# Masked embedding-bag sums over 32 tables, by counting and by gathering

A Trainium2 kernel in raw Bass, and a series of changes to it. Each change is traced through the code, then its result is given.

The first 15 features are pooled by counting: the vector engine builds one-hot operands, the tensor engine multiplies them into PSUM counts, the scalar engine saves these to `counts[h]`, and the tensor engine multiplies the counts by the table, cut into three bf16 parts. The other 17 features are pooled by gathering: bags are sorted by length into 68 tiles, GpSimd gathers table rows into four buffers that serve five slots, and the vector engine adds them. In each trip of its feature loop the vector engine interleaves one-hots with `add_rows`, `read_sums`, `clean_gathered` and `clean_pooled`, while the scalar engine interleaves `save_counts` with `refill`. SP loads the tables and stores `pooled`. Counting semaphores such as `onehots_ready`, `counted`, `counts_saved`, `added` and `buffer_zeroed` order the engines, and the preparation scratch lies in `counts[1]` until counting needs it.

## The reference

~~~python
import numpy as np
import jax
import jax.numpy as jnp
def _softmax(x, axis=-1):
    return jax.nn.softmax(x, axis=axis)
def _gelu(x):
    return jax.nn.gelu(x, approximate=True)
def _silu(x):
    return jax.nn.silu(x)
def _sigmoid(x):
    return jax.nn.sigmoid(x)
def _layernorm(x, axis=-1, eps=1e-05):
    m = jnp.mean(x, axis=axis, keepdims=True)
    v = jnp.var(x, axis=axis, keepdims=True)
    return (x - m) / jnp.sqrt(v + eps)
def _scatter_add(tgt, idx, src, axis=0):
    return tgt.at[idx].add(src)
def _segment_sum(src, seg, n):
    return jax.ops.segment_sum(src, seg, n)
kernel_name = 'mk_rec_standalone_d1_rec_r8_12985b'
def setup_inputs(seed: int=0):
    np.random.seed(seed)
    _w = jnp.asarray
    def _rec_inputs():
        import jax
        import jax.numpy as jnp
        _rk = jax.random.key(seed)
        r_ids = jax.random.randint(jax.random.fold_in(_rk, 1), (512, 32, 20), 0, 12500, jnp.int32)
        r_lengths = jax.random.randint(jax.random.fold_in(_rk, 2), (512, 32), 0, 21, jnp.int32)
        return (r_ids, r_lengths)
    r_ids, r_lengths = _rec_inputs()
    def _L0_rec_setup():
        import jax, jax.numpy as jnp
        import numpy as np
        B, F, V, L, E = (512, 32, 12500, 20, 64)
        key = jax.random.key(seed)
        k1, k2, k3 = jax.random.split(key, 3)
        ids = jax.random.randint(k1, (B, F, L), 0, V, dtype=jnp.int64)
        lengths = jax.random.randint(k2, (B, F), 0, L + 1, dtype=jnp.int64)
        tables = jax.random.normal(k3, (F, V, E), dtype=jnp.float32) * 0.02
        return {'ids': ids, 'lengths': lengths, 'tables': tables}
    _L0_rec_all = _L0_rec_setup()
    _L0_rec_in = {k: v for k, v in _L0_rec_all.items() if k in ('tables',)}
    del _L0_rec_all
    return {'r_ids': r_ids, 'r_lengths': r_lengths, 'L0_rec_tables': _L0_rec_in['tables']}
def reference(r_ids, r_lengths, L0_rec_tables):
    import jax
    import jax.numpy as jnp
    def _L0_rec_ref(ids, lengths, tables):
        import jax, jax.numpy as jnp
        import numpy as np
        B, F, V, L, E = (512, 32, 12500, 20, 64)
        F_, V_, E_ = tables.shape
        Bq, _, L_ = ids.shape
        flat = tables.reshape(F_ * V_, E_)
        offs = jnp.arange(F_, dtype=ids.dtype)[None, :, None] * V_
        emb = flat[ids + offs]
        mask = (jnp.arange(L_) < lengths[..., None]).astype(emb.dtype)
        pooled = jnp.einsum('bfle,bfl->bfe', emb, mask)
        out = pooled.reshape(Bq, F_ * E_)
        return jnp.nan_to_num(out)
    y = _L0_rec_ref(r_ids, r_lengths, L0_rec_tables)
    return y
_drawn_inputs = setup_inputs
def setup_inputs(seed=0):
    import zlib
    import numpy as np
    out = dict(_drawn_inputs(seed))
    spreads = {}
    factors = {}
    for name, (base, spread) in spreads.items():
        noise = np.random.default_rng([zlib.crc32(name.encode()), seed]).standard_normal(out[name].shape)
        drawn = base * np.exp(spread * noise) if base else spread * noise
        out[name] = jnp.asarray(drawn.astype(out[name].dtype))
    for name, factor in factors.items():
        out[name] = (out[name] * factor).astype(out[name].dtype)
    return out
~~~

## The kernel

This version passes the check below.

~~~python
from contextlib import ExitStack
import concourse.bass as bass
from concourse import mybir
P = 128
M = 15
TRIO = 3
GROUP = 2 * TRIO
SETS = 3
PARTS = 3
CHUNKS = 7
PER_CHUNK = 6
LAG = 3
SLOW = 2
BUFFERS = 4
FIFTH = (0, 2, 1, 3, 4)
UP = (True, True, False, False, True)
BUFFER = (0, 1, 0, 2, 3)
SLOTS = len(BUFFER)
BEGIN = 2
EARLY = 1
NEXT = ((2, 0), (1, 1), (0, 1), (3, 1), (4, 1))
SKIP = 1 << 22
DMA_SCRATCH = 15 * 1024
FMAX = 3.4028234663852886e38
MAGIC = 12582912.0
ALU = mybir.AluOpType
ACT = mybir.ActivationFunctionType
F32 = mybir.dt.float32
F16 = mybir.dt.float16
BF16 = mybir.dt.bfloat16
I32 = mybir.dt.int32
U8 = mybir.dt.uint8
AX_X = mybir.AxisListType.X
def geometry(B, V):
    J = -(-V // P)
    HALF = B // 2
    return J, HALF, 1 + CHUNKS * PER_CHUNK
def build_embedding_bag(nc, ids, lengths, tables, lookup_ids, lookup_lengths, lookup_place, ramps, triangle,
                        out_counted, out_gathered):
    B, F, L = ids.shape
    _, V, E = tables.shape
    J, HALF, GROUPS = geometry(B, V)
    G = F - M
    BLOCKS = B // P
    TILES = BLOCKS * G
    RANKS = TILES * P
    RECORD = L + 1
    WIDE = J * TRIO
    JC = J // CHUNKS
    CE = JC * E
    PADDED = GROUPS * GROUP
    N = M * 2 * GROUPS
    FULL, EXTRA = TILES // SLOTS, TILES % SLOTS
    TAKES = [FULL + (1 if k < EXTRA else 0) for k in range(SLOTS)]
    by_fifth = sorted(range(SLOTS), key=lambda k: FIFTH[k])
    FIRST = [sum(TAKES[m] for m in by_fifth[:FIFTH[k]]) for k in range(SLOTS)]
    COLUMN = [sum(TAKES[:k]) for k in range(SLOTS)]
    assert 0 < EXTRA and EXTRA >= EARLY and M - 2 <= FULL <= M and J % CHUNKS == 0 and PADDED >= HALF
    assert TRIO * L <= 64 and WIDE <= 512 and HALF == 2 * P and 2 * PARTS * E <= 512
    assert (M - 1) * V + J * P <= F * V and F * V + SKIP < 1 << 24
    table_rows = tables.rearrange("f v e -> (f v) e")
    sorted_records = nc.dram_tensor("sorted_records", (RANKS, RECORD), I32, kind="Internal").ap()
    counted_rows = out_counted.rearrange("(m p) n -> p m n", p=P)
    with ExitStack() as ctx:
        def sb(name, shape, dt):
            return ctx.enter_context(nc.sbuf_tensor(name, shape, dt))
        def psum(name, shape, dt):
            return ctx.enter_context(nc.psum_tensor(name, shape, dt))
        def sem(name):
            return ctx.enter_context(nc.semaphore(name))
        counts = [sb(f"counts{h}", [P, J, PADDED], BF16) for h in range(2)]
        table = sb("table", [P, PARTS, J * E], F32)
        onehot_p = sb("onehot_p", [P, PER_CHUNK // 2 + 1, P, 2], BF16)
        onehot_j = sb("onehot_j", [P, PER_CHUNK + 1, WIDE], BF16)
        ramp = sb("ramp", [P, 2 * P + WIDE], F16)
        place = sb("place", [P, 2], F32)
        p_of = sb("p_of", [P, N], U8)
        p_now = sb("p_now", [P, 2, GROUPS], F16)
        j_of = sb("j_of", [P, N], F16)
        pooled = sb("pooled", [P, BLOCKS * E], F32)
        row_now = sb("row_now", [P, BUFFERS, RECORD], I32)
        rows = sb("rows", [P, BUFFERS, L * E], F32)
        summed = sb("summed", [P, SLOTS * E], F32)
        place_summed = sb("place_summed", [P, SLOTS], I32)
        gathered = sb("gathered", [P, SLOTS * E], F32)
        place_now = sb("place_now", [P, SLOTS], I32)
        depth = sb("depth", [P, TILES], I32)
        arrival = sb("arrival", [P, TILES], I32)
        zero = sb("zero", [P, 1], F32)
        is_nan = sb("is_nan", [P, max(BLOCKS, SLOTS) * E], U8)
        rank = summed[:].bitcast(I32)[:, 0:TILES]
        FIRST_COLUMNS = slice(0, 2 * GROUPS)
        OTHER_COLUMNS = slice(2 * GROUPS, N)
        scratch = counts[1][:].rearrange("p a b -> p (a b)").bitcast(I32)
        at = [0]
        def piece(n, dt=I32):
            at[0] += n
            v = scratch[:, at[0] - n:at[0]]
            return v if dt == I32 else v.bitcast(dt)
        look_id, look_len = piece(N), piece(N)
        work_a, work_b = piece(N, F32), piece(N, F32)
        id_tile = piece(TILES * L).rearrange("p (k n) -> p k n", k=BLOCKS)
        len_tile = piece(TILES)
        first_row = piece(G * L).rearrange("p (f l) -> p f l", l=L)
        position = piece(G * L).rearrange("p (f l) -> p f l", l=L)
        masked = piece(G * L).rearrange("p (f l) -> p f l", l=L)
        value = piece(L + 1)
        last_rank = piece(TILES)
        length = piece(TILES, F32)
        has = piece((L + 1) * TILES, F32)
        until = piece((L + 1) * TILES, F32)
        before = piece(L + 1, F32)
        shift = piece(L + 1, F32)
        below = piece(L + 1, F32)
        rank_f, depth_f, arrival_f = piece(TILES, F32), piece(TILES, F32), piece(TILES, F32)
        halves = piece(P + L + 1).bitcast(F16)
        tri, has_sum, before_h = halves[:, 0:2 * P], halves[:, 2 * P:2 * P + L + 1], halves[:, 2 * P + L + 1:2 * (P + L + 1)]
        record_words = rows[:].rearrange("p s n -> p (s n)").bitcast(I32)[:, (BUFFERS * L * E - TILES * RECORD):]
        records = record_words.rearrange("p (t w) -> p t w", w=RECORD)
        pairs = [psum(f"pairs{s}", [P, 2, 512], F32) for s in range(SETS)]
        sums = [psum(f"sums{h}", [P, 512], F32) for h in range(2)]
        ramps_in = sem("ramps_in")
        first_lookups_in = sem("first_lookups_in")
        other_lookups_in = sem("other_lookups_in")
        gather_ids_in = sem("gather_ids_in")
        iotas_done = sem("iotas_done")
        prepared = sem("prepared")
        table_in = [sem(f"table_in{c}") for c in range(CHUNKS)]
        table_landed = sem("table_landed")
        rest_done = sem("rest_done")
        parts_ready = sem("parts_ready")
        table_used = sem("table_used")
        onehots_ready = sem("onehots_ready")
        counted = sem("counted")
        counts_saved = sem("counts_saved")
        sums_done = sem("sums_done")
        sums_read = sem("sums_read")
        p_now_ready = sem("p_now_ready")
        clean_step = sem("clean_step")
        waited = sem("waited")
        pooled_ready = sem("pooled_ready")
        pooled_stored = sem("pooled_stored")
        pooled_free = sem("pooled_free")
        lengths_in = sem("lengths_in")
        length_counts = sem("length_counts")
        ranked = sem("ranked")
        records_ready = sem("records_ready")
        records_out = sem("records_out")
        rows_zeroed = sem("rows_zeroed")
        records_gone = sem("records_gone")
        first_rows_in = sem("first_rows_in")
        depths_ready = sem("depths_ready")
        buffer_zeroed = [sem(f"buffer_zeroed{s}") for s in range(SLOTS)]
        row_now_in = [sem(f"row_now_in{s}") for s in range(SLOTS)]
        gathered_free = sem("gathered_free")
        fill_begun = sem("fill_begun")
        rows_in = [sem(f"rows_in{s}") for s in range(SLOTS)]
        added = sem("added")
        gathered_ready = sem("gathered_ready")
        gathered_stored = sem("gathered_stored")
        def group(f, h, c, i):
            return f * (2 * GROUPS) + c * PER_CHUNK + (h * GROUPS + i + 1)
        def buffer_p(i):
            return (0, 0) if i < 0 else (1 + i // 2, i % 2)
        def pair(h, i):
            return pairs[(h + i + 1) % SETS]
        def tile(b, k):
            return FIRST[k] + b if UP[k] else FIRST[k] + TAKES[k] - 1 - b
        def first_in_buffer(k):
            return BUFFER.index(BUFFER[k]) == k
        def known(n, below):
            return isinstance(n, int) and n < below
        block = ctx.enter_context(nc.Block())
        @block.sync
        def _(sp):
            sp.dma_start(look_id[:, FIRST_COLUMNS], lookup_ids[:, FIRST_COLUMNS]).then_inc(first_lookups_in, 16)
            sp.dma_start(look_len[:, FIRST_COLUMNS], lookup_lengths[:, FIRST_COLUMNS]).then_inc(first_lookups_in, 16)
            sp.dma_start(place[:], lookup_place).then_inc(ramps_in, 16)
            sp.dma_start(ramp[:], ramps).then_inc(ramps_in, 16)
            sp.dma_start(look_id[:, OTHER_COLUMNS], lookup_ids[:, OTHER_COLUMNS]).then_inc(other_lookups_in, 16)
            sp.dma_start(look_len[:, OTHER_COLUMNS], lookup_lengths[:, OTHER_COLUMNS]).then_inc(other_lookups_in, 16)
            sp.sem_inc(pooled_free, 1)
            def load(f, c):
                src = table_rows[bass.ds(f * V, J * P), :].rearrange("(p j) e -> p (j e)", j=J)
                sp.dma_start(table[:, 0, c * CE:(c + 1) * CE], src[:, c * CE:(c + 1) * CE]).then_inc(table_in[c], 16)
            def report(f, c):
                sp.wait_ge(table_in[c], f * 16 + 16)
                sp.sem_inc(table_landed, 1)
            def store(f):
                sp.wait_ge(pooled_ready, f + 1)
                sp.dma_start(counted_rows[:, :, bass.ds(f * E, E)],
                             pooled[:].rearrange("p (m e) -> p m e", e=E)).then_inc(pooled_stored, 16)
                sp.wait_ge(pooled_stored, f * 16 + 16)
                sp.sem_inc(pooled_free, 1)
            for c in range(CHUNKS):
                load(0, c)
            for c in range(CHUNKS):
                report(0, c)
            with sp.Fori(1, M) as f:
                for c in range(CHUNKS):
                    if c < CHUNKS - 1:
                        sp.wait_ge(table_used, (f - 1) * (CHUNKS - 1) + (c + 1))
                    else:
                        sp.wait_ge(sums_done, 2 * f)
                    load(f, c)
                    if c:
                        report(f, c - 1)
                report(f, CHUNKS - 1)
                store(f - 1)
            store(M - 1)
        @block.gpsimd
        def _(pool):
            for out, pattern, base, by in (
                (value, [[1, L + 1]], 0, 0),
                (first_row, [[V, G], [0, L]], M * V, 0),
                (position, [[0, G], [1, L]], 0, 0),
                (records[:, :, L], [[P, TILES]], 0, 1),
            ) + tuple(
                (last_rank[:, COLUMN[k]:COLUMN[k] + TAKES[k]], [[P if UP[k] else -P, TAKES[k]]], tile(0, k) * P + P - 1, 0)
                for k in range(SLOTS)
            ):
                nc.gpsimd.iota(out, pattern=pattern, base=base, channel_multiplier=by).then_inc(iotas_done, 1)
            last_row = pool.to_reg(F * V - 1)
            pool.sem_inc(gathered_free, 1)
            room = BUFFERS * L * E - TILES * RECORD
            all_rows = rows[:].rearrange("p s n -> p (s n)")
            nc.gpsimd.memset(all_rows[:, 0:room], 0.0).then_inc(rows_zeroed, 1)
            pool.wait_ge(records_ready, 1)
            for t in range(TILES):
                nc.gpsimd.indirect_dma_start(
                    out=sorted_records, out_offset=bass.IndirectOffsetOnAxis(ap=rank[:, t:t + 1], axis=0),
                    in_=records[:, t, :], in_offset=None).then_inc(records_out, 16)
            pool.wait_ge(records_out, 16 * TILES)
            for k in range(SLOTS):
                if first_in_buffer(k):
                    nc.gpsimd.dma_start(row_now[:, BUFFER[k], :],
                                        sorted_records[tile(0, k) * P:(tile(0, k) + 1) * P, :]).then_inc(first_rows_in, 16)
            nc.gpsimd.memset(record_words, 0).then_inc(records_gone, 1)
            pool.wait_ge(records_gone, 1)
            pool.wait_ge(rows_zeroed, 1)
            for k in range(SLOTS):
                if first_in_buffer(k):
                    pool.sem_inc(buffer_zeroed[k], 1)
            pool.wait_ge(depths_ready, 1)
            pool.wait_ge(first_rows_in, 16 * BUFFERS)
            def gather(b, k):
                pool.wait_ge(buffer_zeroed[k], b + 1)
                refills = b if first_in_buffer(k) else b + 1
                if not known(refills, 1):
                    pool.wait_ge(row_now_in[k], refills * 16)
                pool.sem_inc(fill_begun, 1)
                n = pool.value_load(depth[0:1, bass.ds(b + COLUMN[k], 1)], min_val=1, max_val=L)
                with ExitStack() as deeper:
                    for l in range(L):
                        if l:
                            deeper.enter_context(pool.If(n > l))
                        nc.gpsimd.indirect_dma_start(
                            out=rows[:, BUFFER[k], l * E:(l + 1) * E], out_offset=None, in_=table_rows,
                            in_offset=bass.IndirectOffsetOnAxis(ap=row_now[:, BUFFER[k], l:l + 1], axis=0),
                            bounds_check=last_row, oob_is_err=False).then_inc(rows_in[k], 16)
            def put(b, slots):
                pool.wait_ge(gathered_ready, b + 1)
                pool.sem_inc(fill_begun, 1)
                for k in range(slots):
                    nc.gpsimd.indirect_dma_start(
                        out=out_gathered, out_offset=bass.IndirectOffsetOnAxis(ap=place_now[:, k:k + 1], axis=0),
                        in_=gathered[:, k * E:(k + 1) * E], in_offset=None).then_inc(gathered_stored, 16)
            def free_gathered(b):
                pool.wait_ge(gathered_stored, (b + 1) * (16 * SLOTS))
                pool.sem_inc(gathered_free, 1)
            def batch(b, slots, first=False):
                for k in range(slots):
                    if k == 2 and not first:
                        put(b - 1, SLOTS)
                    if k == 4 and not first:
                        free_gathered(b - 1)
                    gather(b, k)
                if not first and slots < 3:
                    put(b - 1, SLOTS)
                if not first and slots < SLOTS:
                    free_gathered(b - 1)
            batch(0, SLOTS, first=True)
            with pool.Fori(1, FULL) as b:
                batch(b, SLOTS)
            batch(FULL, EXTRA)
            put(FULL, EXTRA)
            pool.wait_ge(gathered_stored, 16 * TILES)
        @block.scalar
        def _(act):
            act.dma_start(len_tile.rearrange("p (k f) -> p k f", k=BLOCKS),
                          lengths[:, M:F].rearrange("(k p) f -> p k f", p=P)).then_inc(lengths_in, 16)
            act.dma_start(tri, triangle).then_inc(lengths_in, 16)
            act.dma_start(id_tile, ids[:, M:F, :].rearrange("(k p) f l -> p k (f l)", p=P)).then_inc(gather_ids_in, 16)
            def save_counts(f, h, c, i):
                g = PER_CHUNK * c + (i + 1)
                act.wait_ge(counted, group(f, h, c, i) + 1)
                dst = counts[h][:, :, bass.ds(g * GROUP, GROUP)].rearrange("p j (t b) -> p t j b", t=2)
                src = pair(h, i)[:, :, 0:WIDE].rearrange("p t (j b) -> p t j b", b=TRIO)
                nc.scalar.activation(dst, src, ACT.Copy).then_inc(counts_saved, 1)
            def refill(b, k):
                act.wait_ge(added, b * SLOTS + (k + 1))
                n, later = NEXT[k]
                act.dma_start(row_now[:, BUFFER[k], :],
                              sorted_records[bass.ds(tile(b + later, n) * P, P), :]).then_inc(row_now_in[n], 16)
                nc.scalar.activation(rows[:, BUFFER[k], :], zero[:].to_broadcast([P, L * E]),
                                     ACT.Copy).then_inc(buffer_zeroed[n], 1)
            def feature(f):
                for h in range(2):
                    save_counts(f, h, 0, -1)
                    turns = (((0, 2, 2, (1,)), (2, 4, 2, (2,)), (4, CHUNKS, 2, ())),
                             ((0, 1, 2, (3,)), (1, 6, 2, (4,)), (6, CHUNKS, 1, (0,))))[h]
                    if h == 1 and isinstance(f, int) and f == 1:
                        turns = (0, BEGIN + 1, 1, (0,)), (BEGIN + 1, CHUNKS, 1, ())
                    for lo, hi, back, slots in turns:
                        with act.Fori(lo, hi) as c:
                            for i in range(PER_CHUNK):
                                save_counts(f, h, c, i)
                        for k in slots:
                            if not isinstance(f, int) or refilled(f - back, k):
                                refill(f - back, k)
            def refilled(b, k):
                n, later = NEXT[k]
                return 0 <= b < TAKES[k] and b + later < TAKES[n]
            for f in range(2):
                feature(f)
            with act.Fori(2, FULL) as f:
                feature(f)
            for f in range(FULL, M):
                feature(f)
            for b in range(M - 2, FULL + 1):
                for k in range(SLOTS):
                    if (b > M - 2 or k > 0) and refilled(b, k):
                        refill(b, k)
        @block.tensor
        def _(pe):
            def count(f, h, c, i):
                n = group(f, h, c, i)
                pe.wait_ge(onehots_ready, n + 1)
                free = n - (SETS - 2 if h == 0 and c == 0 and i < 1 else SETS - 1)
                if not known(free, 1):
                    pe.wait_ge(counts_saved, free)
                k, x = buffer_p(i)
                for t in range(2):
                    last = nc.tensor.matmul(pair(h, i)[:, t, 0:WIDE], onehot_p[64 * t:64 * t + 64, k, :, x],
                                            onehot_j[64 * t:64 * t + 64, i + 1, :], start=True, stop=True)
                last.then_inc(counted, 1)
            parts = table[:].bitcast(BF16).rearrange("p t (j e x) -> p t j e x", e=E, x=2)
            def multiply(h, j0, j1):
                for j in range(j0, j1):
                    for k in range(HALF // P):
                        last = nc.tensor.matmul(sums[h][:, k * PARTS * E:(k + 1) * PARTS * E],
                                                counts[h][:, j, k * P:(k + 1) * P], parts[:, :, j, :, 1],
                                                start=(j == 0 and k == 0), stop=(j == J - 1), skip_group_check=True)
                if j1 == J:
                    last.then_inc(sums_done, 1)
                elif h == 1 and j1 % JC == 0:
                    last.then_inc(table_used, 1)
            def phase(f, h, with_counts=True, with_products=True):
                if with_counts:
                    count(f, h, 0, -1)
                if with_products:
                    pe.wait_ge(counts_saved, group(f, h, 0, -1))
                    free = 2 * f + (h - 1)
                    if not known(free, 1):
                        pe.wait_ge(sums_read, free)
                for c in range(CHUNKS):
                    for i in range(PER_CHUNK):
                        if with_counts:
                            count(f, h, c, i)
                        if with_products:
                            if h == 1 and i == 0:
                                pe.wait_ge(parts_ready, f * CHUNKS + (c + 1))
                            multiply(1 - h, c * JC + i * JC // PER_CHUNK, c * JC + (i + 1) * JC // PER_CHUNK)
                    if c == 0 and not with_products:
                        rank_lengths()
            def rank_lengths():
                pe.wait_ge(length_counts, 1)
                nc.tensor.matmul(sums[0][:, 0:L + 1], tri[:, 0:P], has_sum, start=True, stop=False)
                nc.tensor.matmul(sums[0][:, 0:L + 1], tri[:, P:2 * P], before_h, start=False, stop=True)
                nc.tensor.matmul(sums[1][:, 0:L + 1], tri[:, P:2 * P], before_h, start=True, stop=True).then_inc(ranked, 1)
            phase(0, 0, with_products=False)
            phase(0, 1)
            with pe.Fori(1, M) as f:
                for h in range(2):
                    phase(f, h)
            phase(M, 0, with_counts=False)
        @block.vector
        def _(dve):
            done = [0]
            def step(ins):
                done[0] += 1
                ins.then_inc(prepared, 1)
                dve.wait_ge(prepared, done[0])
            def rows_of_block(k):
                idx = records[:, k * G:(k + 1) * G, 0:L]
                lens = len_tile[:, k * G:(k + 1) * G].unsqueeze(2).to_broadcast([P, G, L])
                nc.vector.tensor_tensor(masked, position, lens, ALU.is_ge)
                step(nc.vector.tensor_tensor(idx, id_tile[:, k, :].rearrange("p (f l) -> p f l", l=L), first_row, ALU.add))
                step(nc.vector.scalar_tensor_tensor(out=idx, in0=masked, scalar=float(SKIP), in1=idx,
                                                    op0=ALU.mult, op1=ALU.add))
            def by_value(x):
                return x.rearrange("p (v t) -> p v t", t=TILES)
            def over_tiles(x):
                return x.unsqueeze(2).to_broadcast([P, L + 1, TILES])
            def count_lengths():
                step(nc.vector.tensor_scalar(length, len_tile, 0.0, float(L), ALU.max, ALU.min))
                step(nc.vector.tensor_tensor(by_value(has), length.unsqueeze(1).to_broadcast([P, L + 1, TILES]),
                                             over_tiles(value), ALU.is_equal))
                step(nc.vector.tensor_tensor_scan(until, has, has, 0.0, ALU.add, ALU.max))
                ends = by_value(until)[:, :, TILES - 1]
                nc.vector.memset(before[:, 0:1], 0.0)
                step(nc.vector.tensor_copy(before[:, 1:L + 1], ends[:, 0:L]))
                nc.vector.tensor_copy(before_h, before)
                nc.vector.tensor_tensor(has_sum, ends, before, ALU.subtract).then_inc(length_counts, 1)
            def rank_bags():
                dve.wait_ge(ranked, 1)
                step(nc.vector.scalar_tensor_tensor(out=shift, in0=sums[0][:, 0:L + 1], scalar=-1.0, in1=before,
                                                    op0=ALU.add, op1=ALU.subtract))
                nc.vector.tensor_copy(below, sums[1][:, 0:L + 1])
                step(nc.vector.tensor_tensor(by_value(until), by_value(until), over_tiles(shift), ALU.add))
                step(nc.vector.tensor_tensor(until, until, has, ALU.mult))
                step(nc.vector.tensor_reduce(out=rank_f, in_=until.rearrange("p (v t) -> p t v", t=TILES),
                                             axis=AX_X, op=ALU.add))
                nc.vector.tensor_copy(rank, rank_f).then_inc(records_ready, 1)
            def find_depths():
                fits = has[:, 0:TILES * L].rearrange("p (t l) -> p t l", l=L)
                step(nc.vector.tensor_tensor(fits, below[:, 1:L + 1].unsqueeze(1).to_broadcast([P, TILES, L]),
                                             last_rank.unsqueeze(2).to_broadcast([P, TILES, L]), ALU.is_le))
                step(nc.vector.tensor_reduce(out=depth_f, in_=fits, axis=AX_X, op=ALU.add))
                step(nc.vector.tensor_scalar(depth_f, depth_f, 1.0, None, ALU.max))
                for k in range(SLOTS):
                    mine = slice(COLUMN[k], COLUMN[k] + TAKES[k])
                    nc.vector.tensor_tensor_scan(arrival_f[:, mine], depth_f[:, mine], depth_f[:, mine], 0.0, ALU.add, ALU.max)
                step(nc.vector.tensor_copy(depth[:], depth_f))
                step(nc.vector.tensor_scalar(arrival[:], arrival_f, 16.0, None, ALU.mult))
                dve.sem_inc(depths_ready, 1)
            def columns_of_lookups(part):
                a, b = work_a[:, part], work_b[:, part]
                step(nc.vector.tensor_scalar(a, look_id[:, part], 1.0 / J, 0.5 / J - 0.5, ALU.mult, ALU.add))
                step(nc.vector.tensor_scalar(b, a, MAGIC, MAGIC, ALU.add, ALU.subtract))
                nc.vector.tensor_copy(p_of[:, part], b)
                step(nc.vector.scalar_tensor_tensor(out=a, in0=b, scalar=-float(J), in1=look_id[:, part],
                                                    op0=ALU.mult, op1=ALU.add))
                step(nc.vector.tensor_scalar(b, a, float(TRIO), place[:, 1:2], ALU.mult, ALU.add))
                step(nc.vector.scalar_tensor_tensor(out=j_of[:, part], in0=look_len[:, part], scalar=place[:, 0:1], in1=b,
                                                    op0=ALU.is_gt, op1=ALU.mult))
            def between(c):
                if c == 0:
                    dve.wait_ge(iotas_done, 4 + SLOTS)
                    dve.wait_ge(lengths_in, 32)
                    count_lengths()
                elif c <= 2:
                    if c == 1:
                        dve.wait_ge(gather_ids_in, 16)
                    for k in range((c - 1) * BLOCKS // 2, c * BLOCKS // 2):
                        rows_of_block(k)
                elif c == 3:
                    rank_bags()
                elif c == 5:
                    dve.wait_ge(other_lookups_in, 32)
                    columns_of_lookups(OTHER_COLUMNS)
                elif c == 6:
                    find_depths()
            ramp_twice = ramp[:, 0:2 * P].rearrange("p (n x) -> p n x", x=2)
            def onehots(f, h, c, i):
                n = group(f, h, c, i)
                free = n - (PER_CHUNK - 2) if i % 2 == 0 else n - (PER_CHUNK - 1)
                if not known(free, 1):
                    dve.wait_ge(counted, free)
                k, x = buffer_p(i)
                if i < 0:
                    nc.vector.tensor_scalar(onehot_p[:, k, :, x], ramp_twice[:, :, 0], p_of[:, bass.ds(n, 1)], None,
                                            ALU.is_equal)
                elif x == 0:
                    mine = p_now[:, h, bass.ds(c * PER_CHUNK + (i + 1), 2)]
                    nc.vector.tensor_tensor(onehot_p[:, k, :, :], ramp_twice,
                                            mine.unsqueeze(1).to_broadcast([P, P, 2]), ALU.is_equal)
                nc.vector.tensor_scalar(onehot_j[:, i + 1, :], ramp[:, 2 * P:], j_of[:, bass.ds(n, 1)], None,
                                        ALU.is_equal).then_inc(onehots_ready, 1)
            def start_half(f, h):
                nc.vector.tensor_copy(p_now[:, h, :], p_of[:, bass.ds(group(f, h, 0, -1), GROUPS)]).then_inc(p_now_ready, 1)
                onehots(f, h, 0, -1)
                dve.wait_ge(p_now_ready, 2 * f + (h + 1))
                dve.sem_inc(waited, 1)
            def upper_halves(t):
                return table[:, t, :].bitcast(BF16).rearrange("p (n x) -> p n x", x=2)[:, :, 1]
            def cut_rest(f, c, part, parts, k):
                sl = bass.ds(c * CE + part * CE // parts, CE // parts)
                if part == 0:
                    dve.wait_ge(table_landed, f * CHUNKS + c + 1)
                nc.vector.tensor_tensor(table[:, 1, sl], table[:, 0, sl], upper_halves(0)[:, sl],
                                        ALU.subtract).then_inc(rest_done, 1)
            def cut_low(f, c, part, parts, k):
                sl = bass.ds(c * CE + part * CE // parts, CE // parts)
                dve.wait_ge(rest_done, f * (CHUNKS + SLOW) + k + 1)
                cut = nc.vector.tensor_tensor(table[:, 2, sl], table[:, 1, sl], upper_halves(1)[:, sl], ALU.subtract)
                if part == parts - 1:
                    cut.then_inc(parts_ready, 1)
            def nan_to_num(y, x, k):
                w = x.shape[1]
                nc.vector.tensor_tensor(is_nan[:, 0:w], x, x, ALU.not_equal).then_inc(clean_step, 1)
                nc.vector.tensor_scalar(y, x, FMAX, -FMAX, ALU.min, ALU.max).then_inc(clean_step, 1)
                dve.wait_ge(clean_step, k * 2 + 2)
                dve.sem_inc(waited, 1)
                return nc.vector.copy_predicated(y, is_nan[:, 0:w], zero[:].to_broadcast([P, w]))
            def read_sums(f, h):
                dve.wait_ge(sums_done, 2 * f + (h + 1))
                if h == 0:
                    dve.wait_ge(pooled_free, f + 1)
                nc.vector.tensor_reduce(
                    out=pooled[:, 2 * h * E:2 * (h + 1) * E].rearrange("p (k e) -> p k e", e=E),
                    in_=sums[h][:, 0:2 * PARTS * E].rearrange("p (k t e) -> p k e t", t=PARTS, e=E),
                    axis=AX_X, op=ALU.add).then_inc(sums_read, 1)
            def clean_pooled(f, uses):
                dve.wait_ge(sums_read, 2 * f + 3)
                nan_to_num(pooled[:], pooled[:], uses).then_inc(pooled_ready, 1)
            def add_rows(b, k):
                rows_then = dve.value_load(arrival[0:1, bass.ds(b + COLUMN[k], 1)], min_val=16, max_val=16 * L * (FULL + 1))
                dve.wait_ge(rows_in[k], rows_then)
                nc.vector.tensor_reduce(out=summed[:, k * E:(k + 1) * E],
                                        in_=rows[:, BUFFER[k], :].rearrange("p (l e) -> p e l", e=E),
                                        axis=AX_X, op=ALU.add)
                nc.vector.tensor_copy(place_summed[:, k:k + 1], row_now[:, BUFFER[k], L:L + 1]).then_inc(added, 1)
            def clean_gathered(b, slots, uses):
                dve.wait_ge(added, b * SLOTS + slots)
                dve.wait_ge(gathered_free, b + 1)
                nc.vector.tensor_copy(place_now[:, 0:slots], place_summed[:, 0:slots])
                nan_to_num(gathered[:, 0:slots * E], summed[:, 0:slots * E], uses).then_inc(gathered_ready, 1)
            def chunk(f, h, c, *cut):
                for i in range(PER_CHUNK):
                    onehots(f, h, c, i)
                    if cut and i == 1:
                        cut_rest(f, *cut)
                    if cut and i == 4:
                        cut_low(f, *cut)
            def feature(f):
                served = not known(f, 2)
                start_half(f, 0)
                chunk(f, 0, 0)
                if served:
                    add_rows(f - 2, 1)
                with dve.Fori(1, LAG) as c:
                    chunk(f, 0, c)
                read_sums(f - 1, 0)
                if served:
                    add_rows(f - 2, 2)
                with dve.Fori(0, SLOW) as c:
                    chunk(f, 0, c * 2 + LAG, c, 0, 2, c * 2)
                    chunk(f, 0, c * 2 + (LAG + 1), c, 1, 2, c * 2 + 1)
                if served:
                    add_rows(f - 2, 3)
                second_half(f)
            def second_half(f):
                served = not known(f, 2)
                start_half(f, 1)
                very_first = isinstance(f, int) and f == 1
                for lo, hi in ((0, BEGIN), (BEGIN, CHUNKS - SLOW)) if very_first else ((0, CHUNKS - SLOW),):
                    with dve.Fori(lo, hi) as c:
                        chunk(f, 1, c, c + SLOW, 0, 1, c + 2 * SLOW)
                    if very_first and hi == BEGIN:
                        add_rows(0, 0)
                if served:
                    add_rows(f - 2, 4)
                if not known(f, 1):
                    read_sums(f - 1, 1)
                chunk(f, 1, CHUNKS - 2)
                if served:
                    clean_gathered(f - 2, SLOTS, uses_before(f))
                if served:
                    add_rows(f - 1, 0)
                chunk(f, 1, CHUNKS - 1)
                if not known(f, 1):
                    if served:
                        dve.wait_ge(gathered_ready, f - 1)
                    clean_pooled(f - 1, uses_before(f) + 1 if served else 0)
            def uses_before(f):
                return 2 * f - 3
            def first_half_of_all():
                start_half(0, 0)
                for c in range(CHUNKS):
                    if c < LAG:
                        chunk(0, 0, c)
                    else:
                        k = c - LAG
                        chunk(0, 0, c, k // 2, k % 2, 2, k)
                    between(c)
            nc.vector.memset(zero[:], 0.0)
            dve.sem_inc(sums_read, 1)
            dve.wait_ge(ramps_in, 32)
            dve.wait_ge(first_lookups_in, 32)
            columns_of_lookups(FIRST_COLUMNS)
            first_half_of_all()
            second_half(0)
            feature(1)
            with dve.Fori(2, M) as f:
                feature(f)
            uses = uses_before(M)
            for b in range(M - 2, FULL + 1):
                slots = SLOTS if b < FULL else EXTRA
                for k in range(EARLY if b == M - 2 else 0, slots):
                    add_rows(b, k)
                clean_gathered(b, slots, uses)
                uses += 1
            for h in range(2):
                read_sums(M - 1, h)
            clean_pooled(M - 1, uses)
def kernel(r_ids, r_lengths, L0_rec_tables):
    import numpy as np
    import concourse.bacc as bacc
    from concourse.bass_utils import run_bass_kernel_spmd
    ids, lengths, tables = (np.ascontiguousarray(a) for a in (r_ids, r_lengths, L0_rec_tables))
    B, F, L = ids.shape
    _, V, E = tables.shape
    J, HALF, GROUPS = geometry(B, V)
    TILES = B // P * (F - M)
    def by_group(a):
        padded = np.zeros((2, GROUPS * GROUP, M, L), a.dtype)
        padded[:, :HALF] = a.reshape(2, HALF, M, L)
        there = np.zeros((2, 64, M, 2, GROUPS), a.dtype)
        there[:, :TRIO * L] = padded.reshape(2, GROUPS, 2, TRIO, M, L).transpose(2, 3, 5, 4, 0, 1).reshape(
            2, TRIO * L, M, 2, GROUPS)
        return there.reshape(P, M * 2 * GROUPS)
    place = np.zeros((2, 64, 2), np.float32)
    place[:, :, 0] = 1 << 20
    place[:, :TRIO * L, 0] = np.arange(TRIO * L) % L
    place[:, :TRIO * L, 1] = 1 + np.arange(TRIO * L) // L
    ramps = np.concatenate([np.arange(2 * P) // 2, 1 + np.arange(J * TRIO)]).astype(np.float16)
    arrays = {
        "ids": ids,
        "lengths": lengths,
        "tables": tables,
        "lookup_ids": by_group(ids[:, :M]),
        "lookup_lengths": by_group(np.broadcast_to(lengths[:, :M, None], (B, M, L))),
        "lookup_place": place.reshape(P, 2),
        "ramps": np.tile(ramps, (P, 1)),
        "triangle": np.concatenate([np.triu(np.ones((P, P)), 1), np.ones((P, P))], axis=1).astype(np.float16),
    }
    nc = bacc.Bacc("TRN2", target_bir_lowering=False, num_devices=1, dynamic_dma_scratch_size=DMA_SCRATCH)
    args = [nc.dram_tensor(n, a.shape, mybir.dt.from_np(a.dtype), kind="ExternalInput").ap()
            for n, a in arrays.items()]
    args.append(nc.dram_tensor("out_counted", (B, M * E), F32, kind="ExternalOutput").ap())
    args.append(nc.dram_tensor("out_gathered", (TILES * P, E), F32, kind="ExternalOutput").ap())
    build_embedding_bag(nc, *args)
    got = run_bass_kernel_spmd(nc, [arrays], core_ids=[0]).results[0]
    tiles = got["out_gathered"].reshape(B // P, F - M, P, E).transpose(0, 2, 1, 3).reshape(B, (F - M) * E)
    return np.concatenate([got["out_counted"], tiles], axis=1)
~~~

## The check

Each version is built for the chip and then run in the instruction-level simulator with its race detector on. The run must end, and the outputs must be finite and agree with the reference within bounds. A version can fail by a data race (a PSUM bank conflict among them), a semaphore race, a deadlock, NaN or inf, wrong values, a read of memory that it has not written, or a refusal by the build. The simulator fills memory that was never written with NaN and refuses most reads of bytes that still belong to an earlier tile.

## Change 1, to the kernel above

This one passes the check and is taken as given; some later changes start from it.

~~~diff
--- before.py
+++ after.py
@@ -16,8 +16,7 @@
 UP = (True, True, False, False, True)
 BUFFER = (0, 1, 0, 2, 3)
 SLOTS = len(BUFFER)
-BEGIN = 2
-EARLY = 1
+EARLY = 2
 NEXT = ((2, 0), (1, 1), (0, 1), (3, 1), (4, 1))
 SKIP = 1 << 22
 DMA_SCRATCH = 15 * 1024
@@ -307,11 +306,8 @@
             def feature(f):
                 for h in range(2):
                     save_counts(f, h, 0, -1)
-                    turns = (((0, 2, 2, (1,)), (2, 4, 2, (2,)), (4, CHUNKS, 2, ())),
-                             ((0, 1, 2, (3,)), (1, 6, 2, (4,)), (6, CHUNKS, 1, (0,))))[h]
-                    if h == 1 and isinstance(f, int) and f == 1:
-                        turns = (0, BEGIN + 1, 1, (0,)), (BEGIN + 1, CHUNKS, 1, ())
-                    for lo, hi, back, slots in turns:
+                    for lo, hi, back, slots in (((0, 1, 2, (1,)), (1, 4, 2, (2,)), (4, CHUNKS, 2, ())),
+                                                ((0, 1, 2, (3, 4)), (1, 2, 1, (0,)), (2, CHUNKS, 1, ())))[h]:
                         with act.Fori(lo, hi) as c:
                             for i in range(PER_CHUNK):
                                 save_counts(f, h, c, i)
@@ -534,45 +530,34 @@
                     if cut and i == 4:
                         cut_low(f, *cut)
             def feature(f):
-                served = not known(f, 2)
                 start_half(f, 0)
-                chunk(f, 0, 0)
-                if served:
-                    add_rows(f - 2, 1)
-                with dve.Fori(1, LAG) as c:
+                with dve.Fori(0, LAG) as c:
                     chunk(f, 0, c)
                 read_sums(f - 1, 0)
-                if served:
+                if not known(f, 2):
                     add_rows(f - 2, 2)
                 with dve.Fori(0, SLOW) as c:
                     chunk(f, 0, c * 2 + LAG, c, 0, 2, c * 2)
                     chunk(f, 0, c * 2 + (LAG + 1), c, 1, 2, c * 2 + 1)
-                if served:
-                    add_rows(f - 2, 3)
+                if not known(f, 2):
+                    for k in range(3, SLOTS):
+                        add_rows(f - 2, k)
+                    clean_gathered(f - 2, SLOTS, uses_before(f))
                 second_half(f)
             def second_half(f):
-                served = not known(f, 2)
                 start_half(f, 1)
-                very_first = isinstance(f, int) and f == 1
-                for lo, hi in ((0, BEGIN), (BEGIN, CHUNKS - SLOW)) if very_first else ((0, CHUNKS - SLOW),):
-                    with dve.Fori(lo, hi) as c:
-                        chunk(f, 1, c, c + SLOW, 0, 1, c + 2 * SLOW)
-                    if very_first and hi == BEGIN:
-                        add_rows(0, 0)
-                if served:
-                    add_rows(f - 2, 4)
+                chunk(f, 1, 0, SLOW, 0, 1, 2 * SLOW)
+                if not known(f, 1):
+                    add_rows(f - 1, 0)
+                with dve.Fori(1, CHUNKS - SLOW) as c:
+                    chunk(f, 1, c, c + SLOW, 0, 1, c + 2 * SLOW)
                 if not known(f, 1):
                     read_sums(f - 1, 1)
-                chunk(f, 1, CHUNKS - 2)
-                if served:
-                    clean_gathered(f - 2, SLOTS, uses_before(f))
-                if served:
-                    add_rows(f - 1, 0)
-                chunk(f, 1, CHUNKS - 1)
+                with dve.Fori(CHUNKS - SLOW, CHUNKS) as c:
+                    chunk(f, 1, c)
                 if not known(f, 1):
-                    if served:
-                        dve.wait_ge(gathered_ready, f - 1)
-                    clean_pooled(f - 1, uses_before(f) + 1 if served else 0)
+                    clean_pooled(f - 1, 0 if known(f, 2) else uses_before(f) + 1)
+                    add_rows(f - 1, 1)
             def uses_before(f):
                 return 2 * f - 3
             def first_half_of_all():
~~~

## Change 2, on top of change 1

~~~diff
--- before.py
+++ after.py
@@ -303,29 +303,29 @@
                               sorted_records[bass.ds(tile(b + later, n) * P, P), :]).then_inc(row_now_in[n], 16)
                 nc.scalar.activation(rows[:, BUFFER[k], :], zero[:].to_broadcast([P, L * E]),
                                      ACT.Copy).then_inc(buffer_zeroed[n], 1)
-            def feature(f):
+            def feature(f, served):
                 for h in range(2):
                     save_counts(f, h, 0, -1)
-                    for lo, hi, back, slots in (((0, 1, 2, (1,)), (1, 4, 2, (2,)), (4, CHUNKS, 2, ())),
-                                                ((0, 1, 2, (3, 4)), (1, 2, 1, (0,)), (2, CHUNKS, 1, ())))[h]:
+                    turns = {0: ((0, 2), (2, CHUNKS)), 1: ((0, 1), (1, CHUNKS - SLOW + 1), (CHUNKS - SLOW + 1, CHUNKS))}[h]
+                    slots = {0: ((0,), ()), 1: ((1,), (2,), (3, 4))}[h]
+                    for (lo, hi), ks in zip(turns, slots):
                         with act.Fori(lo, hi) as c:
                             for i in range(PER_CHUNK):
                                 save_counts(f, h, c, i)
-                        for k in slots:
-                            if not isinstance(f, int) or refilled(f - back, k):
-                                refill(f - back, k)
+                        for k in ks:
+                            if served and (not isinstance(f, int) or refilled(f - 1, k)):
+                                refill(f - 1, k)
             def refilled(b, k):
                 n, later = NEXT[k]
-                return 0 <= b < TAKES[k] and b + later < TAKES[n]
-            for f in range(2):
-                feature(f)
-            with act.Fori(2, FULL) as f:
-                feature(f)
-            for f in range(FULL, M):
-                feature(f)
-            for b in range(M - 2, FULL + 1):
+                return b < TAKES[k] and b + later < TAKES[n]
+            feature(0, False)
+            with act.Fori(1, min(M, FULL)) as f:
+                feature(f, True)
+            for f in range(min(M, FULL), M):
+                feature(f, True)
+            for b in range(M - 1, FULL + 1):
                 for k in range(SLOTS):
-                    if (b > M - 2 or k > 0) and refilled(b, k):
+                    if refilled(b, k):
                         refill(b, k)
         @block.tensor
         def _(pe):
~~~

The change makes the scalar engine's `feature(f)` issue all five refills of batch `f - 1`, at new points between its `save_counts` loops. Two things are to be checked: whether the vector engine can reach each `added` count awaited in `refill` while the scalar engine saves no further counts, and whether the new loops and tail issue each required refill exactly once.

In the first half of feature 1 the scalar engine saves the opening group and chunks 0 and 1, so `counts_saved` stands at 86 + 13 = 99. It then calls `refill(0, 0)`, which waits for `added` of 1. That increment belongs to `add_rows(0, 0)`, which the vector engine issues after `chunk(f, 1, 0, SLOW, 0, 1, 2 * SLOW)`, in the second half.

In chunk 2 the tensor engine counts group n once `counts_saved` is n - 2. Groups 99 to 101 pass and make `counted` 102; group 102 needs 100 and stops. The vector engine needs `counted` of n - 4 at an even `i`; for group 107, chunk 3 with `i` of 2, that is 103. Scalar waits for vector, vector for tensor, and tensor for the hundredth save: the circle is closed.

Features 1 to 12 issue every refill of batches 0 to 11, features 13 and 14 those that `refilled` admits, and the tail range is empty, so each occurs once. `refill(f - 1, 1)` also stands ahead of its add, at the end of feature f, but slot 0 stops feature 1 first.

Verdict: it deadlocks.

Result: the version deadlocked.

~~~text
DeadlockException: Deadlock detected!
simulate(): machine quiescent with 17 timeline(s) still parked — deadlock:
  Core 0: ACT waits for DVE, DVE waits for PE, PE waits for ACT.
  The program has branches, so an instruction said to be still to come may never run.
  Core 0: ACT is stuck at I-2282 (RegisterMove, just before kernel.py:302): added (Sem154) is 0 and must be >= 1. DVE I-5644 (TensorCopy, kernel.py:519) would add 1, but comes 62 instructions after I-6878, where DVE is stuck; 7 more instructions would add to it.
  Core 0: DVE is stuck at I-6878 (FusedRegOps, just before kernel.py:472): counted (Sem118) is 102 and must be >= 103. PE I-3726 (Matmult, kernel.py:340) adds 1 on each pass of its loop, and PE is stuck in that loop at I-3897; 85 more instructions would add to it.
  Core 0: PE is stuck at I-3897 (Matmult, kernel.py
~~~

## Change 3, on top of change 1

~~~diff
--- before.py
+++ after.py
@@ -236,10 +236,6 @@
                                         sorted_records[tile(0, k) * P:(tile(0, k) + 1) * P, :]).then_inc(first_rows_in, 16)
             nc.gpsimd.memset(record_words, 0).then_inc(records_gone, 1)
             pool.wait_ge(records_gone, 1)
-            pool.wait_ge(rows_zeroed, 1)
-            for k in range(SLOTS):
-                if first_in_buffer(k):
-                    pool.sem_inc(buffer_zeroed[k], 1)
             pool.wait_ge(depths_ready, 1)
             pool.wait_ge(first_rows_in, 16 * BUFFERS)
             def gather(b, k):
~~~

The change removes GpSimd's wait on `rows_zeroed` and its initial increments of `buffer_zeroed[k]` for the first slot of each buffer. Two things are to be checked: whether the zeros written to `rows` are ordered before the first gathers into it, and whether `buffer_zeroed[k]` reaches the count of 1 that `gather(0, k)` awaits for every slot.

The removed wait covered the `memset` of `all_rows[:, 0:room]`, issued ahead of `nc.gpsimd.memset(record_words, 0)`; both span all 128 partitions. The Trainium skill's TensorE page calls each Q7 core a strict FIFO, and its GPSIMD page says an instruction completes when all eight cores have written. So `pool.wait_ge(records_gone, 1)` follows both, and the zeros are ordered.

`buffer_zeroed[k]` now rises only in `refill`. By `NEXT`, slot 0's semaphore is raised by slot 2's refill, so its first increment is `refill(0, 2)`, in the scalar engine's feature 2. `gather(0, 0)` awaits 1 and finds 0, and GpSimd stops.

In feature 1 the vector engine makes one-hots through group 135, the end of chunk 0 of the second half. Then `add_rows(0, 0)` waits for `rows_in[0]`, which `gather(0, 0)` must raise first. The tensor engine needs `onehots_ready` of 137 for group 136, and the scalar engine needs `counted` of 137 to save it. GpSimd waits for scalar, scalar for tensor, tensor for vector and vector for GpSimd: a deadlock.

Verdict: it deadlocks.

Result: the version deadlocked.

~~~text
DeadlockException: Deadlock detected!
simulate(): machine quiescent with 13 timeline(s) still parked — deadlock:
  Core 0: PL waits for ACT, ACT waits for PE, PE waits for DVE, DVE waits for PL.
  The program has branches, so an instruction said to be still to come may never run.
  Core 0: PL is stuck at I-413 (EventSemaphore, just before kernel.py:247): buffer_zeroed0 (Sem137) is 0 and must be >= 1. ACT I-2655 (Activation, kernel.py:300) would add 1, but comes 81 instructions after I-2404, where ACT is stuck; 2 more instructions would add to it.
  Core 0: ACT is stuck at I-2404 (Activation, kernel.py:294): counted
~~~

## Change 4, to the kernel above

~~~diff
--- before.py
+++ after.py
@@ -124,6 +124,7 @@
         other_lookups_in = sem("other_lookups_in")
         gather_ids_in = sem("gather_ids_in")
         iotas_done = sem("iotas_done")
+        columns_ready = sem("columns_ready")
         prepared = sem("prepared")
         table_in = [sem(f"table_in{c}") for c in range(CHUNKS)]
         table_landed = sem("table_landed")
@@ -170,6 +171,19 @@
             return BUFFER.index(BUFFER[k]) == k
         def known(n, below):
             return isinstance(n, int) and n < below
+        COLUMN_STEPS = 9
+        def columns_of_lookups(engine, part, step):
+            a, b, id_f = work_a[:, part], work_b[:, part], look_id[:, part].bitcast(F32)
+            step(engine.tensor_copy(id_f, look_id[:, part]))
+            step(engine.tensor_scalar(a, id_f, 1.0 / J, 0.5 / J - 0.5, ALU.mult, ALU.add))
+            step(engine.tensor_scalar(b, a, MAGIC, MAGIC, ALU.add, ALU.subtract))
+            engine.tensor_copy(p_of[:, part], b)
+            step(engine.tensor_scalar(a, b, -float(J), None, ALU.mult))
+            step(engine.tensor_tensor(b, a, id_f, ALU.add))
+            step(engine.tensor_scalar(a, b, float(TRIO), place[:, 1:2], ALU.mult, ALU.add))
+            step(engine.tensor_scalar(b, look_len[:, part], place[:, 0:1], 0.0, ALU.subtract, ALU.max))
+            step(engine.tensor_scalar(b, b, 1.0, None, ALU.min))
+            step(engine.tensor_tensor(j_of[:, part], a, b, ALU.mult))
         block = ctx.enter_context(nc.Block())
         @block.sync
         def _(sp):
@@ -225,6 +239,14 @@
             room = BUFFERS * L * E - TILES * RECORD
             all_rows = rows[:].rearrange("p s n -> p (s n)")
             nc.gpsimd.memset(all_rows[:, 0:room], 0.0).then_inc(rows_zeroed, 1)
+            done = [0]
+            def step(ins):
+                done[0] += 1
+                ins.then_inc(columns_ready, 1)
+                pool.wait_ge(columns_ready, done[0])
+            pool.wait_ge(ramps_in, 32)
+            pool.wait_ge(other_lookups_in, 32)
+            columns_of_lookups(nc.gpsimd, OTHER_COLUMNS, step)
             pool.wait_ge(records_ready, 1)
             for t in range(TILES):
                 nc.gpsimd.indirect_dma_start(
@@ -434,16 +456,6 @@
                 step(nc.vector.tensor_copy(depth[:], depth_f))
                 step(nc.vector.tensor_scalar(arrival[:], arrival_f, 16.0, None, ALU.mult))
                 dve.sem_inc(depths_ready, 1)
-            def columns_of_lookups(part):
-                a, b = work_a[:, part], work_b[:, part]
-                step(nc.vector.tensor_scalar(a, look_id[:, part], 1.0 / J, 0.5 / J - 0.5, ALU.mult, ALU.add))
-                step(nc.vector.tensor_scalar(b, a, MAGIC, MAGIC, ALU.add, ALU.subtract))
-                nc.vector.tensor_copy(p_of[:, part], b)
-                step(nc.vector.scalar_tensor_tensor(out=a, in0=b, scalar=-float(J), in1=look_id[:, part],
-                                                    op0=ALU.mult, op1=ALU.add))
-                step(nc.vector.tensor_scalar(b, a, float(TRIO), place[:, 1:2], ALU.mult, ALU.add))
-                step(nc.vector.scalar_tensor_tensor(out=j_of[:, part], in0=look_len[:, part], scalar=place[:, 0:1], in1=b,
-                                                    op0=ALU.is_gt, op1=ALU.mult))
             def between(c):
                 if c == 0:
                     dve.wait_ge(iotas_done, 4 + SLOTS)
@@ -456,9 +468,6 @@
                         rows_of_block(k)
                 elif c == 3:
                     rank_bags()
-                elif c == 5:
-                    dve.wait_ge(other_lookups_in, 32)
-                    columns_of_lookups(OTHER_COLUMNS)
                 elif c == 6:
                     find_depths()
             ramp_twice = ramp[:, 0:2 * P].rearrange("p (n x) -> p n x", x=2)
@@ -588,8 +597,10 @@
             dve.sem_inc(sums_read, 1)
             dve.wait_ge(ramps_in, 32)
             dve.wait_ge(first_lookups_in, 32)
-            columns_of_lookups(FIRST_COLUMNS)
+            columns_of_lookups(nc.vector, FIRST_COLUMNS, step)
             first_half_of_all()
+            dve.wait_ge(columns_ready, COLUMN_STEPS)
+            dve.sem_inc(waited, 1)
             second_half(0)
             feature(1)
             with dve.Fori(2, M) as f:
~~~

The change runs `columns_of_lookups` for `OTHER_COLUMNS` on GpSimd, using float ids and a clamped difference for the length test, and awaits `columns_ready` before `second_half(0)`. Two things are to be checked: whether the rewritten arithmetic gives the same `p_of` and `j_of`, and whether `COLUMN_STEPS` covers every GpSimd access to scratch in `counts[1]` before `save_counts` writes there.

Ids lie below 12500, so copying them to fp32 in place is exact. `a` equals p + (j + 0.5) / 98 - 0.5, about 0.005 or more inside the rounding boundaries, so `MAGIC` yields p. Then -98 p plus the id gives j, and 3 j plus the place is a small integer. Lengths and `place[:, 0:1]` are integers, with 1 << 20 in padding rows; `subtract`, `max` with 0 and `min` with 1 give 1 exactly where `is_gt` holds. `p_of` and `j_of` are unchanged.

`columns_of_lookups` calls `step` nine times, the ninth writing `j_of`; the unstepped copy to `p_of` precedes the fourth in each core's strict FIFO. The vector engine awaits 9 before `second_half(0)`. The first write to `counts[1]`, `save_counts(0, 1, 0, -1)`, needs `counted` of 44, hence `onehots_ready` of 44, raised in `start_half(0, 1)` after that wait. GpSimd's iotas ended under `iotas_done` of 9. Apart from their own predecessors, the steps await only SP's unconditional loads through `ramps_in` and `other_lookups_in`, so the wait closes no circle.

Verdict: it passes the check.

Result: the version passed the check.

## Change 5, on top of change 4

~~~diff
--- before.py
+++ after.py
@@ -599,9 +599,9 @@
             dve.wait_ge(first_lookups_in, 32)
             columns_of_lookups(nc.vector, FIRST_COLUMNS, step)
             first_half_of_all()
-            dve.wait_ge(columns_ready, COLUMN_STEPS)
+            second_half(0)
+            dve.wait_ge(columns_ready, 5)
             dve.sem_inc(waited, 1)
-            second_half(0)
             feature(1)
             with dve.Fori(2, M) as f:
                 feature(f)
~~~

The change moves the vector engine's wait on `columns_ready` from before `second_half(0)` to after it and lowers the awaited count from `COLUMN_STEPS` to 5. Two things are to be checked: whether `p_of` and `j_of` for `OTHER_COLUMNS` are complete before `feature(1)` reads them, and whether GpSimd is done with its scratch in `counts[1]` before `save_counts` overwrites it.

`step` is called nine times on GpSimd, and the fifth call is `step(engine.tensor_tensor(b, a, id_f, ALU.add))`. The copy to `p_of` is issued before the fourth, and each Q7 core is a strict FIFO, so a count of 5 covers `p_of`. `j_of` is written by the ninth. `feature(1)` reads `j_of` from column 86 on with four steps unordered, which is one fault.

`look_id`, `work_a` and `work_b` are pieces of `counts[1]`. `save_counts(0, 1, 0, -1)` writes words 129 j to 129 j + 2 of it for 98 values of j, a stripe that crosses all three pieces. It waits for `counted` of 44, hence `onehots_ready` of 44, raised by `start_half(0, 1)` inside `second_half(0)`. The vector engine's wait on `columns_ready` now stands after that, and the first half waits on GpSimd only through `iotas_done`.

So the scalar engine's write has no order against the GpSimd steps, among them the fifth, which reads `work_a` and `look_id`: a data race. It is met before the fault on `j_of`, because `second_half(0)` precedes `feature(1)`.

Verdict: it fails with a data race.

Result: the version failed with a data race.

~~~text
RaceCondition: Single-core race (core 0)
WRITE(counts1) without proper synchronization with prior op READ(counts1) which is Pool instruction #21, but this WRITE is only synchronized with Pool instructions through #14.
Prior Instruction I-209 :  PL TensorTensor wait:S[columns_ready]>=4 out=[dt.float32@counts1_set+3956:[[12642, 128], [1, 1204]]] in=[dt.float32@counts1_set+2666:[[12642, 128], [1, 1204]], dt.float32@counts1_set+86:[[12642, 128], [1, 1204]]] op=AluOpType.add  update:S[columns_ready]++1
Current Instruction I-2152 : ACT Activation wait:S[counted]>=44 out=[dt.bfloat16@counts1_set:[[25284, 128], [3, 2], [258, 98], [1, 3]]] in=[dt.float32@pairs1_set:[[1024, 128], [512, 2], [1, 294]], 0, 1, 0] func=ActivationFunctionType.Copy  update:S[counts_saved]++1
~~~
